# A change to a kernel

A Trainium2 kernel in raw Bass. Each change is traced through the code before it is run; then its result is given, and at the end why.

## The inputs

From the reference program:

~~~python
kernel_name = 'mk_adaln_d1_jaxref_r4_8b40f5'
~~~

The reference program's inputs, by name, type and shape:

~~~text
L0_attn_x: float32 [4, 1024, 256]
L0_attn_Wq: float32 [256, 256]
L0_attn_bq: float32 [256]
L0_attn_Wk: float32 [256, 256]
L0_attn_bk: float32 [256]
L0_attn_Wv: float32 [256, 256]
L0_attn_bv: float32 [256]
L0_ffn_gate_w: float32 [256, 8]
L0_ffn_dense_1_w: float32 [8, 1024, 256]
L0_ffn_dense_1_b: float32 [8, 1024]
L0_ffn_dense_2_w: float32 [8, 256, 512]
L0_ffn_dense_2_b: float32 [8, 256]
L0_c: float32 [4, 256]
L0_wmod: float32 [256, 1536]
~~~

## The kernel

This version passes the check below. Parts that the changes do not touch are left out, as marked.

~~~python
import math
from contextlib import ExitStack
import numpy as np
import concourse.bass as bass
from concourse import mybir
ALU = mybir.AluOpType
ACT = mybir.ActivationFunctionType
F32 = mybir.dt.float32
BF16 = mybir.dt.bfloat16
FP16 = mybir.dt.float16
I32 = mybir.dt.int32
U32 = mybir.dt.uint32
AX_X = mybir.AxisListType.X
P = 128
BATCH, SEQ, D = 4, 1024, 256
TOKENS = BATCH * SEQ
KD = D // P
EXPERTS, HID = 8, 512
KF = HID // P
TOP_K = 2
BLK = 512
NBLK = TOKENS // BLK
TPB = BLK // P
TILES = TOKENS // P
PAIRS = TOKENS * TOP_K
PCOLS = PAIRS // P
SUB = 2
MT = SUB * P
BIG = PAIRS // MT
SMALL = EXPERTS - 1
MOE_TILES = BIG + SMALL
SLOT_COLS = SUB * BIG + SMALL
ROW = 2 * D + 4
OUT_ROWS = TOKENS + SUB * P
EPS_UNIT, EPS_LN = 1e-8, 1e-5
ALPHA, LIMIT = 1.702, 9.0
KEY, VAL, QRY = 0, 1, 2
SX, SW, SH = 8.0, 64.0, 16.0
SUP = SX * SW
GLU_TOP = LIMIT / (1.0 + math.exp(-ALPHA * LIMIT))
XG = 6
# ... lines 42 to 48 stand in the diff
HI, LO = 0, 1
SPLIT = ((HI, HI), (LO, HI), (HI, LO))
WCH = 1024
RE, IM = 0, 1
def subs(t):
    return 1 if t in NARROW else SUB
def rows_to(t):
    return sum(subs(i) for i in range(t))
def col_of(t):
    return SUB * BIG + NARROW.index(t) if t in NARROW else rows_to(t) - sum(n < t for n in NARROW)
def moved(t, ring, first=0):
    return 16 * sum(subs(i) for i in range(first + (t - first) % ring, t + 1, ring))
def psum_plan():
    items = []
    for t in range(-1, NBLK + 2):
        if t + 1 < NBLK:
            items += [("z", t + 1, i) for i in range(6)]
        if t == -1:
            items += [("ny", 0, 0), ("lo", 0, 0)]
        elif t == 0:
            items += [("pre", 0, 0), ("ny", 1, 0), ("row", 0, 0), *(("lo", 1, i) for i in range(4))]
            continue
        elif t < NBLK:
            items.append(("lo", t + 1, 0))
            if t + 1 < NBLK:
                items.append(("ny", t + 1, 0))
        if t < NBLK:
            items.append(("lo", t + 1, 1))
# ... lines 77 to 80 left out
        if t < NBLK:
            items.append(("lo", t + 1, 2))
        if 0 <= t < NBLK:
            items.append(("row", t, 0))
        if t < NBLK:
            items.append(("lo", t + 1, 3))
    return {item: n for n, item in enumerate(items)}, items
def adaln_moe_kernel(nc, x, wqkv, bqkv, gate_w, w1, b1, w2, b2, c_t, wmod, dft, idft, ident, tri, iota, ramp, out):
# ... lines 89 to 97 left out
    with ExitStack() as ctx:
        def sb(name, shape, dt=F32):
            return ctx.enter_context(nc.sbuf_tensor(name, shape, dt))
        def sem(name):
            return ctx.enter_context(nc.semaphore(name))
        def sems(name, n):
            return [sem(f"{name}{i}") for i in range(n)]
        w1_sb = sb("w1_sb", [P, 2, EXPERTS * KD * 2 * HID], FP16)
        w_stage = sb("w_stage", [P, 2, WCH])
        ident_sb = sb("ident_sb", [P, P])
        ident_h = sb("ident_h", [P, P], FP16)
        ident_sw = sb("ident_sw", [P, P])
        ident_neg = sb("ident_neg", [P, P], FP16)
# ... lines 111 to 144 left out
        h2_parts = carve(TPB * D).bitcast(FP16).rearrange("p (j a d) -> p j a d", j=TPB, a=2)
# ... lines 146 to 151 left out
        gate_h = carve(KD * EXPERTS).bitcast(FP16).rearrange("p (a k e) -> p a k e", a=2, k=KD)
# ... lines 153 to 166 left out
        warm = sq.rearrange("p c r n -> p (c r n)")[:, 0:(P + BLK) // 2].bitcast(FP16)
# ... lines 168 to 178 left out
        w2_sb = carve(EXPERTS * KF * D).bitcast(FP16).rearrange("p (a n) -> p a n", a=2)
        xg_raw = carve(XG * SUB * ROW)
        xg = xg_raw.bitcast(FP16).rearrange("p (s u d) -> p s u d", s=XG, u=SUB)
        xg_rows = xg_raw.bitcast(I32).rearrange("p (s u d) -> p s u d", s=XG, u=SUB)
        xg_t = carve(2 * SUB * D).bitcast(FP16).rearrange("p (s c n) -> p s c n", s=2, c=2 * KD)
        gs = carve(SUB * HID).rearrange("p (f n) -> p f n", f=KF)
        vv = carve(2 * SUB * HID).rearrange("p (s f n) -> p s f n", s=2, f=KF)
        hid = carve(2 * SUB * HID).bitcast(FP16).rearrange("p (s a f n) -> p s a f n", s=2, a=2, f=KF)
# ... lines 187 to 195 left out
        te_word = carve(SIX + 1).bitcast(I32)
# ... lines 197 to 201 left out
        tile_e = carve(TE)
        words = carve(SIX + 1)
# ... lines 204 to 208 left out
        hi_hot = carve(SLOT_COLS * PCOLS // 2).bitcast(FP16).rearrange("p (i c) -> p i c", c=PCOLS)
        hi_val = carve(SLOT_COLS * PCOLS // 2).bitcast(FP16).rearrange("p (i c) -> p i c", c=PCOLS)
        PARTS = 4
        PC = PCOLS // PARTS
        in_part = carve(PCOLS // 2).bitcast(FP16)
# ... lines 214 to 217 left out
        lo_hot = carve(P * PCOLS // 2).bitcast(FP16).rearrange("p (i c) -> p i c", c=PCOLS)
        ramp_sb = carve((P + 1) * PCOLS // 2).bitcast(FP16)
# ... lines 220 to 233 left out
        lo16 = carve(PCOLS // 2).bitcast(FP16)
        hi16 = carve(PCOLS // 2).bitcast(FP16)
        small = carve(14 * EXPERTS).rearrange("p (a e) -> p a e", e=EXPERTS)
        base_b = carve(EXPERTS // 2).bitcast(BF16)
        odd_e, room = carve(SMALL), carve(1)
        odd_at = carve(SMALL * EXPERTS).rearrange("p (i e) -> p i e", e=EXPERTS)
# ... lines 240 to 243 left out
        ps = ctx.enter_context(nc.psum_tensor("ps", [P, 8, 512], F32))
        TP, OUT, ROT0 = 0, 2, 4
        def rot(item):
            return ps[:, ROT0 + place[item] % ROT, :]
# ... lines 248 to 265 left out
        (route, w_exp, perm_mm, tiles_ready, w_sub, top_max, top_idx, ramp_in, early_ready, base_ready, late_ready,
         late_mm, rank_mm, lo_made, hi_made, row_made, first_tp, first_x, warm_set) = (
            sem(n) for n in ("route w_exp perm_mm tiles_ready w_sub top_max top_idx ramp_in early_ready base_ready "
# ... lines 269 to 274 left out
        w_lo = sems("w_lo", 2)
        lo_mm, w_hi, gate_split, h2_hi, h2_lo, hid_hi, y_mid = (sem(n) for n in (
            "lo_mm w_hi gate_split h2_hi h2_lo hid_hi y_mid").split())
# ... lines 278 to 286 left out
        def bank_free(e, item):
            n = place[item] - ROT
            if n >= 0:
                kind, t, i = order[n]
                s, v = {"z": (z_ready, 6 * t + i + 1), "ny": (ny_out, 2 * t + 2), "pre": (ny_done, t + 1),
                        "lo": (w_lo[i % 4 // 2], 2 * t + i % 2 + 1),
# ... lines 293 to 295 left out
        W_CHUNKS = W1_CHUNKS + EXPERTS * KF * D // WCH
# ... lines 297 to 300 left out
        def staged(n):
            return w_extra[:, n % 2, :] if stage_of(n) >= 2 else w_stage[:, n % 2, :]
        def arrivals(n):
            return n // 2 + 1 if n < 18 else {9: 1, 10: 10, 11: 2}[n // 2]
        def load_weights(sp, n):
            if n in (18, 19):
                sp.wait_ge(prod_ready, 2 * NBLK)
            elif n >= 20:
                sp.wait_ge(w_lo[n % 2], 2 * (n // 2 - 1))
            elif n >= 2:
                sp.wait_ge(w_lo[n % 2], 2 * (n // 2))
            at = (n if n < W1_CHUNKS else W2_ORDER[n - W1_CHUNKS]) * WCH
            src = (w1 if n < W1_CHUNKS else w2)[:, at:at + WCH]
            sp.dma_start(staged(n), src).then_inc(w_in[stage_of(n)], 16)
        def parts_of(n):
            if n < W1_CHUNKS:
                return [w1_sb[:, a, n * WCH:(n + 1) * WCH] for a in (HI, LO)]
            at = W2_ORDER[n - W1_CHUNKS] * WCH
            return [w2_sb[:, a, at:at + WCH] for a in (HI, LO)]
        @block.sync
        def _(sp):
# ... lines 322 to 375 left out
            for t in range(2, MOE_TILES):
                sp.wait_ge(gathered[t % XG], moved(t, XG))
                sp.wait_ge(up_v, 2 * (t - 1))
                for u in range(subs(t)):
                    sp.dma_start_transpose(xg_t[:, t % 2, :, u * P:(u + 1) * P], xg[:, t % XG, u, 0:2 * D]
                                           ).then_inc(xgt[t % 2], 16)
            for t in range(MOE_TILES - 2, MOE_TILES):
                sp.wait_ge(scattered[t % 2], moved(t, 2))
        @block.tensor
        def _(pe):
            def keep_warm(n, w, cols, bank):
                for _ in range(n):
                    pe.matmul(ps[:, bank, :], w, cols, start=True, stop=True)
            def transform_weights():
                pe.wait_ge(wraw_in, 32)
                for c in range(3):
                    for kd in range(KD):
                        for ke in range(KD):
                            mm = pe.matmul(ps[:, c * KD + kd, 0:NF], wraw[:, c, ke, kd * P:(kd + 1) * P],
# ... lines 395 to 397 left out
            def bias_products():
                pe.wait_ge(bq_in, 32)
                for r in range(3):
                    for ke in range(KD):
                        lhs = dft_sb[:, ke, r * P:(r + 1) * P] if r < 2 else alt_rep
                        mm = pe.matmul(ps[:, 6, 3 * r:3 * r + 3], lhs, bq_sb[:, ke, :],
                                       start=(ke == 0), stop=(ke == KD - 1))
                mm.then_inc(pe_setup, 1)
            def scale_columns():
                pe.wait_ge(sca_in, 16)
                pe.wait_ge(silu_done, 1)
                for w in range(2):
                    for kd in range(KD):
                        for ke in range(KD):
                            at = w * D + kd * P
                            mm = pe.matmul(ps[:, 7, (w * KD + kd) * BATCH:(w * KD + kd + 1) * BATCH],
# ... lines 414 to 416 left out
            def modulation_rows():
                pe.wait_ge(wmod_in, 16)
                for half in range(2):
                    for ke in range(KD):
                        mm = pe.matmul(ps[0:BATCH, OUT + half, :], c_silu[:, ke, :],
# ... lines 422 to 424 left out
            def transpose_rows(src, t, done):
                for k in range(KD):
                    for j in range(TPB):
                        mm = pe.transpose(ps[:, TP + k, j * P:(j + 1) * P], src[:, j, k * P:(k + 1) * P],
# ... lines 429 to 473 left out
            def gate_rows(t):
                pe.wait_ge(h2_lo, t + 1)
                pe.wait_ge(ht_ready, KD * min(t + 4, NBLK))
                for k in range(KD):
                    bank = ps[:, TP + k, :].bitcast(FP16)
                    for a in (HI, LO):
                        for j in range(TPB):
                            mm = pe.transpose(bank[:, a * BLK + j * P:a * BLK + (j + 1) * P],
                                              h2_parts[:, j, a, k * P:(k + 1) * P], ident_h[:])
                    mm.then_inc(tp2_done, 1)
            def gate(t):
                pe.wait_ge(h2t_ready, KD * (t + 1))
                bank_free(pe, ("gate", t, 0))
                for j in range(TPB):
                    n = 0
                    for k in range(KD):
                        cols = h_t[:, k, :].bitcast(FP16)
                        for xa, wa in SPLIT:
                            mm = pe.matmul(rot(("gate", t, 0))[:, j * EXPERTS:(j + 1) * EXPERTS],
                                           cols[:, xa * BLK + j * P:xa * BLK + (j + 1) * P], gate_h[:, wa, k, :],
                                           start=(n == 0), stop=(n == 3 * KD - 1))
                            n += 1
                mm.then_inc(gate_mm, 1)
            def low_piece(t, i):
                if t == 0:
                    pe.wait_ge(gate_split, 4)
                n, at = 2 * t + i // 2, (i % 2) * BLK
                pe.wait_ge(w_hi, n + 1)
                bank_free(pe, ("lo", t, i))
# ... lines 503 to 514 stand in the diff
            def nyquist_row(t):
                pe.wait_ge(ny_done, t + 1)
                bank_free(pe, ("row", t, 0))
                for j in range(TPB):
                    mm = pe.transpose(rot(("row", t, 0))[0:1, j * P:(j + 1) * P], ny_g[:, j:j + 1], ident_sb[:])
                mm.then_inc(row_mm, 1)
            def inverse(t):
                if t == 0:
                    pe.wait_ge(mod_copied, 2)
                if t >= 1:
                    pe.wait_ge(x2_ready, t)
                for j in range(TPB):
                    cols = ps[:, OUT + j // 2, (j % 2) * D:(j % 2 + 1) * D]
# ... lines 528 to 545 left out
            def rank_all():
                pe.wait_ge(w_lo[1], 2 * NBLK + 2)
                pe.wait_ge(base_ready, 1)
                bank = rot(("lo", NBLK, 3)).rearrange("p (e c) -> p e c", e=EXPERTS)
                for at, n, hot, before in ((0, C1, picked, ahead), (C1, C2, picked2, ahead2)):
                    cols = bank[:, :, at:at + n]
# ... lines 552 to 556 left out
            def last_rows(h):
                pe.wait_ge(l_lo, h + 1)
                for k in range(KD):
                    bank = ps[:, TP + k, :].bitcast(FP16)
                    for a in (HI, LO):
                        for j in (2 * h, 2 * h + 1):
                            mm = pe.transpose(bank[:, a * BLK + j * P:a * BLK + (j + 1) * P],
                                              h2_parts[:, j, a, k * P:(k + 1) * P], ident_h[:])
                    mm.then_inc(l_tp, 1)
            def last_gate(h):
                pe.wait_ge(l_ht, KD * (h + 1))
                bank_free(pe, ("gate", LAST, 0))
                for j in (2 * h, 2 * h + 1):
                    n = 0
                    for k in range(KD):
                        cols = h_t[:, k, :].bitcast(FP16)
# ... lines 573 to 578 left out
            def place_pairs():
                pe.wait_ge(l_x2, 2)
                for c in range(PCOLS):
# ... lines 582 to 585 left out
                    mm = pe.matmul(ps[:, OUT, q * P:q * P + SLOT_COLS], lo_hot[:, :, c], hi_val[:, :, c],
# ... lines 587 to 589 left out
            keep_warm(18, warm[:, 0:P], warm[:, P:], 3)
            transform_weights()
            for t in range(-1, NBLK):
                if t == -1:
                    project(0)
                    keep_warm(3, warm[:, 0:P], warm[:, P:], 6)
# ... lines 596 to 624 left out
                if t >= 2:
                    gate(t - 2)
                low_piece(t + 1, 2)
                if t >= 0:
                    nyquist_row(t)
                low_piece(t + 1, 3)
                if t >= 0:
                    inverse(t)
            gate_rows(LAST - 1)
            gate(LAST - 1)
# ... lines 635 to 650 stand in the diff
                                          ident_h[:])
                mm.then_inc(first_tp, 1)
            def up(t, s, e, landed, between=None, wide=MT):
                if landed is None:
                    pe.wait_ge(first_x, t + 1)
                else:
                    pe.wait_ge(xgt[s], landed)
                for half in range(2):
                    for a, freed, done in ((0, gs_ready, up_g), (1, v_ready, up_v)):
                        if not isinstance(t, int) or t >= 1:
                            pe.wait_ge(freed, 2 * t + half - 1)
                        for f in (2 * half, 2 * half + 1):
                            n = 0
                            for k in range(KD):
                                for wa in (HI, LO):
                                    w = w1_sb[:, wa, bass.ds(e * (KD * 2 * HID) + (k * 2 + a) * HID + f * P, P)]
                                    for xa in (HI, LO)[:2 - wa]:
                                        mm = pe.matmul(ps[:, GV + 2 * half + a, (f % 2) * MT:(f % 2) * MT + wide], w,
                                                       xg_t[:, s, xa * KD + k, 0:wide],
# ... lines 670 to 674 left out
            def down(t, s, e, used, parts=SUB):
# ... lines 676 to 678 left out
                for u in range(parts):
                    n = 0
                    for k in range(KF):
                        for wa in (HI, LO):
                            w = w2_sb[:, wa, bass.ds(e * (KF * D) + k * D, D)]
                            for xa in (HI, LO)[:2 - wa]:
                                mm = pe.matmul(ps[:, YB + s, u * D:(u + 1) * D], hid[:, s, xa, k, u * P:(u + 1) * P], w,
                                               start=(n == 0), stop=(n == 3 * KF - 1))
                                n += 1
                mm.then_inc(down_done, 1)
            def experts(n):
                word = pe.value_load(te_word[0:1, bass.ds(n, 1)], min_val=0, max_val=8 ** (XG + 1) - 1)
                return [word >> (3 * m) & 7 for m in range(XG + 1)]
            def six_turns(n, first=False):
                e = experts(n)
                for m in range(XG):
                    t, k = XG * n + m, m + 1
                    arrived = EVEN * n + min(k // 2 * SUB, EVEN) if k % 2 == 0 else ODD * n + k // 2 * SUB
# ... lines 697 to 718 stand in the diff
            nc.scalar.dma_start(c_sb, c_t).then_inc(c_in, 16)
            nc.scalar.dma_start(dft_sb, dft[:, :, 0:NF]).then_inc(wraw_in, 16)
            nc.scalar.dma_start(ident_sb[:], ident).then_inc(ident_in, 16)
            nc.scalar.dma_start(alt_rep, tri[:, 3, :]).then_inc(bq_in, 16)
            nc.scalar.dma_start(bq_sb, bqkv).then_inc(bq_in, 16)
            nc.scalar.dma_start(idft_sb, idft).then_inc(const_in, 16)
            nc.scalar.dma_start(gate_sb, gate_w).then_inc(const_in, 16)
            nc.scalar.dma_start(tri_sb, tri[:, 0:2, :]).then_inc(const_in, 16)
            nc.scalar.dma_start(iota_all[:], iota).then_inc(iota_in, 16)
            act.wait_ge(c_in, 16)
            nc.scalar.activation(c_sig, c_sb, ACT.Sigmoid).then_inc(sig_done, 1)
            def weight_in(n):
                act.wait_ge(pe_setup, n + 1)
                nc.scalar.activation(w_spec[:, n // KD, n % KD, :], ps[:, n, 0:NF], ACT.Copy).then_inc(act_setup, 1)
            def scales_in():
                act.wait_ge(sca_mm, 1)
                nc.scalar.activation(sca_t.rearrange("p w k b -> p (w k b)"), ps[:, 7, 0:4 * BATCH],
                                     ACT.Copy).then_inc(sca_copied, 1)
            def bias_in_columns():
                act.wait_ge(pe_setup, 7)
                nc.scalar.activation(bias_f, ps[:, 6, 0:9], ACT.Copy).then_inc(act_setup, 1)
            def modulation_rows():
                for half in range(2):
                    act.wait_ge(mod_mm, half + 1)
                    nc.scalar.activation(mod_rows[:, 2 * half:2 * half + 2, :],
                                         ps[0:BATCH, OUT + half, :].rearrange("b (m d) -> b m d", m=2),
# ... lines 745 to 757 left out
            def spectra(t):
# ... lines 759 to 761 left out
                for k in range(KD):
# ... lines 763 to 767 left out
                    nc.scalar.activation(h_t[:, k, :], ps[:, TP + k, :], ACT.Identity,
# ... lines 769 to 806 left out
            def gate_rows(t):
                for k in range(KD):
# ... lines 809 to 811 left out
                    nc.scalar.activation(h_t[:, k, :].bitcast(FP16), ps[:, TP + k, :].bitcast(FP16),
                                         ACT.Copy).then_inc(h2t_ready, 1)
            def gate(t):
                act.wait_ge(gate_mm, t + 1)
                nc.scalar.activation(gates[:, t * TPB:(t + 1) * TPB, :],
                                     rot(("gate", t, 0))[:, 0:TPB * EXPERTS].rearrange("p (j e) -> p j e", j=TPB),
                                     ACT.Copy, scale=1.0 / (SX * SW)).then_inc(gate_ready, 1)
            def residual(t):
# ... lines 820 to 822 left out
                nc.scalar.activation(x2, ps[:, OUT:OUT + 2, :].rearrange("p a (j d) -> p (a j) d", d=D),
                                     ACT.Copy).then_inc(x2_ready, 1)
            def split_rows(t):
# ... lines 826 to 831 left out
                nc.scalar.activation(h2_parts[:, :, HI, :], x2, ACT.Copy).then_inc(h2_hi, 1)
            def split_weights(n):
# ... lines 834 to 838 left out
                nc.scalar.activation(parts_of(n)[HI], staged(n), ACT.Copy, scale=SW).then_inc(w_hi, 1)
            def low_piece(t, i):
# ... lines 841 to 843 left out
                nc.scalar.activation(parts_of(2 * t + i // 2)[LO][:, (i % 2) * BLK:(i % 2 + 1) * BLK],
                                     rot(("lo", t, i)), ACT.Copy).then_inc(w_lo[i // 2], 1)
            def low_weights(t):
                act.wait_ge(g_ready, 2 * NBLK)
                for i in range(4):
                    act.wait_ge(lo_mm, 4 * t + i + 1)
                    nc.scalar.activation(parts_of(2 * t + i // 2)[LO][:, (i % 2) * BLK:(i % 2 + 1) * BLK],
                                         ps[:, TP + i % 2, :], ACT.Copy).then_inc(w_lo[i // 2], 1)
            def last_residual(h):
                act.wait_ge(l_idft if h == 0 else idft_done, 1 if h == 0 else NBLK)
                act.wait_ge(nymm, NBLK)
                nc.scalar.activation(x_last[:, 2 * h:2 * h + 2, :],
                                     ps[:, OUT + h, :].rearrange("p (j d) -> p j d", d=D), ACT.Copy).then_inc(l_x2, 1)
# ... lines 857 to 860 left out
            def last_split(h):
# ... lines 862 to 864 left out
                nc.scalar.activation(h2_parts[:, 2 * h:2 * h + 2, HI, :], x2[:, 2 * h:2 * h + 2, :],
                                     ACT.Copy).then_inc(l_hi, 1)
            def last_rows(h):
                for k in range(KD):
                    act.wait_ge(l_tp, KD * h + k + 1)
                    both = [v.bitcast(FP16).rearrange("p (a n) -> p a n", a=2)[:, :, h * 2 * P:(h + 1) * 2 * P]
                            for v in (h_t[:, k, :], ps[:, TP + k, :])]
                    nc.scalar.activation(both[0], both[1], ACT.Copy).then_inc(l_ht, 1)
            def last_gate(h):
                act.wait_ge(l_gate, h + 1)
                at = LAST * TPB + 2 * h
                cols = rot(("gate", LAST, 0))[:, 2 * h * EXPERTS:(2 * h + 2) * EXPERTS]
                nc.scalar.activation(gates[:, at:at + 2, :], cols.rearrange("p (j e) -> p j e", j=2),
                                     ACT.Copy, scale=1.0 / (SX * SW)).then_inc(l_gates, 1)
# ... lines 879 to 885 stand in the diff
                act.wait_ge(g_ready, 2 * (t + 1))
                nc.scalar.activation(prod[0:1, 0, IM, 0:BLK], rot(("row", t, 0))[0:1, :], ACT.Copy).then_inc(row_ready, 1)
            weight_in(0)
            project(0)
            weight_in(1)
            normal_rows(0)
            for n in (2, 3):
                weight_in(n)
            scales_in()
            for n in (4, 5):
# ... lines 896 to 959 left out
            gate(LAST - 1)
            for h in range(2):
                last_rows(h)
                last_gate(h)
            for n in (20, 21):
                split_weights(n)
            act.wait_ge(w_sub, 1)
            nc.scalar.activation(pw_tmp[:, 1, :], pw_tmp[:, 0, :], ACT.Exp).then_inc(w_exp, 1)
            low_weights(9)
            nc.scalar.activation(pcol1[:, 1:2], pcol1[:, 0:1], ACT.Gelu_apprx_sigmoid)
# ... lines 970 to 975 stand in the diff
                    if half == 0 and (not isinstance(t, int) or t >= 1):
                        act.wait_ge(h_ready, t)
                    for f in range(2):
                        ins = nc.scalar.activation(gs[:, 2 * half + f, 0:wide], ps[:, 4 + 2 * half, f * MT:f * MT + wide],
                                                   ACT.Gelu_apprx_sigmoid, scale=1.0 / SUP,
                                                   bias=b1_t[:, bass.ds(e, 1), 0, 2 * half + f])
                    ins.then_inc(gs_ready, 1)
                    if half == 0 and between is not None:
                        between()
            def high(t, s, wide=MT):
                act.wait_ge(h_ready, t + 1)
                if not isinstance(t, int) or t >= 2:
                    act.wait_ge(down_done, t - 1)
                nc.scalar.activation(hid[:, s, HI, :, 0:wide], vv[:, s, :, 0:wide], ACT.Copy,
                                     scale=SH / SUP).then_inc(hid_hi, 1)
            def experts(n):
                word = act.value_load(te_word[0:1, bass.ds(n, 1)], min_val=0, max_val=8 ** (XG + 1) - 1)
                return [word >> (3 * m) & 7 for m in range(XG + 1)]
            def six_turns(n):
                e = experts(n)
                for m in range(XG):
# ... lines 997 to 1012 stand in the diff
                high(t + 1, (t + 1) % 2, wide=P * subs(t + 1))
        @block.vector
        def _(dve):
            V = nc.vector
            V.memset(warm, 0.0).then_inc(warm_set, 1)
            V.memset(eps_col, EPS_LN)
            V.memset(ny_run[:, 0:1], 0.0)
            V.memset(z[:, 0, :, IM, BLK:NB], 0.0).then_inc(ny_zero, 1)
            dve.wait_ge(sig_done, 1)
            V.tensor_tensor(c_silu, c_sb, c_sig, ALU.mult).then_inc(silu_done, 1)
            dve.wait_ge(silu_done, 1)
            def gate_parts():
                dve.wait_ge(ident_in, 16)
                dve.wait_ge(const_in, 48)
                V.tensor_tensor(tri_b[:, 0, :], tri_sb[:, 0, :], ident_sb[:], ALU.subtract)
                V.tensor_copy(tri_b[:, 1, :], tri_sb[:, 1, :])
                V.tensor_copy(ident_h[:], ident_sb[:]).then_inc(gate_split, 1)
                V.tensor_scalar(ident_sw[:], ident_sb[:], SW, None, ALU.mult).then_inc(gate_split, 1)
                V.tensor_scalar(ident_neg[:], ident_sb[:], -1.0, None, ALU.mult).then_inc(gate_split, 1)
                V.tensor_scalar(gate_sb, gate_sb, SW, None, ALU.mult).then_inc(gate_split, 1)
                dve.wait_ge(gate_split, 4)
                V.tensor_copy(gate_h[:, HI], gate_sb).then_inc(gate_split, 1)
                dve.wait_ge(gate_split, 5)
                V.tensor_tensor(gate_h[:, LO], gate_sb, gate_h[:, HI], ALU.subtract).then_inc(gate_split, 1)
# ... lines 1037 to 1073 left out
            def bind(t):
# ... lines 1075 to 1110 left out
                V.tensor_tensor_scan(s_run[:, s, RE, :], prod[:, 0, RE, 0:BLK], prod[:, 1, IM, 0:BLK],
                                     0.0 if first else s_run[:, 1 - s, RE, BLK - 1:BLK],
                                     ALU.add, ALU.subtract).then_inc(scan_ready, 1)
# ... lines 1114 to 1116 left out
            def unbind(t):
# ... lines 1118 to 1126 left out
                V.tensor_tensor(prod[:, 0, IM, 0:BLK], prod[:, 1, RE, 0:BLK], prod[:, 0, IM, 0:BLK], ALU.subtract).then_inc(g_ready, 1)
# ... lines 1128 to 1130 left out
            def low_rows(t):
                dve.wait_ge(h2_hi, t + 1)
                V.tensor_tensor(h2_parts[:, :, LO, :], x2, h2_parts[:, :, HI, :], ALU.subtract).then_inc(h2_lo, 1)
# ... lines 1134 to 1155 left out
            def last_ln2(h):
# ... lines 1157 to 1159 left out
                for j in (2 * h, 2 * h + 1):
                    V.scalar_tensor_tensor(out=x2[:, j, :], in0=x_last[:, j, :], scalar=mv[:, 1, j, 0:1],
                                           in1=mod_bc[:, b, 2, :], op0=ALU.subtract, op1=ALU.mult).then_inc(l_mid, 1)
# ... lines 1163 to 1167 left out
            def last_low(h):
                dve.wait_ge(l_hi, h + 1)
                V.tensor_tensor(h2_parts[:, 2 * h:2 * h + 2, LO, :], x2[:, 2 * h:2 * h + 2, :],
                                h2_parts[:, 2 * h:2 * h + 2, HI, :], ALU.subtract).then_inc(l_lo, 1)
            steps = [0]
            def done(*group):
                for ins in group:
                    ins.then_inc(route, 1)
                steps[0] += len(group)
                dve.wait_ge(route, steps[0])
# ... lines 1178 to 1199 left out
            def ln2_rows(t):
# ... lines 1201 to 1204 left out
                for j in range(TPB):
                    V.scalar_tensor_tensor(out=x2[:, j, :], in0=x2[:, j, :], scalar=mv[:, 1, j, 0:1],
                                           in1=mod_bc[:, b, 2, :], op0=ALU.subtract, op1=ALU.mult).then_inc(h2_mid, 1)
# ... lines 1208 to 1249 left out
            done(V.tensor_scalar(in_part, ramp_c, pcol1[:, 0:1], None, ALU.add),
                 V.tensor_scalar(part_at, iota_sb[:, 0:PARTS], float(P * PC // TOP_K), None, ALU.mult),
                 V.tensor_scalar(near_part.rearrange("p (q h) -> p q h", h=2),
                                 iota_sb[:, 0:PARTS].unsqueeze(2).to_broadcast([P, PARTS, 2]),
                                 float(P * PC // TOP_K), None, ALU.mult))
# ... lines 1255 to 1259 left out
            V.tensor_tensor(pw_tmp[:, 0, :], best[:, :, 1], best[:, :, 0], ALU.subtract).then_inc(w_sub, 1)
# ... lines 1261 to 1265 left out
            done(V.tensor_scalar(count.bitcast(I32), rot(("row", LAST, 0))[:, 0:EXPERTS], float(P - 1), None, ALU.add))
# ... lines 1267 to 1272 left out
            done(V.tensor_tensor(small[:, 7:9, :], small[:, 5:7, :], small[:, 3:5, :], ALU.subtract))
            V.tensor_scalar(base_b, first, float(P), None, ALU.mult).then_inc(base_ready, 1)
            done(V.tensor_scalar(room, upto[:, EXPERTS - 1:EXPERTS], float(SUB * BIG), None, ALU.max))
            done(V.scalar_tensor_tensor(out=lift_e, in0=before, scalar=room, in1=upto, op0=ALU.add, op1=ALU.subtract))
            done(V.scalar_tensor_tensor(out=lift_e, in0=before, scalar=float(SMALL), in1=lift_e, op0=ALU.is_lt,
                                        op1=ALU.mult), V.tensor_scalar(from_e, upto, float(P), None, ALU.mult))
            done(V.tensor_tensor(at_e, lift_e, upto, ALU.add), V.memset(pw_row, 0.0))
            done(V.tensor_scalar(lift_e, lift_e, float(P), None, ALU.mult), V.tensor_tensor(at_e, at_e, odd_f, ALU.mult))
# ... lines 1281 to 1284 left out
            V.tensor_tensor(pw_row[:, :, 1], pw_tmp[:, 1, :], pw_row[:, :, 0], ALU.subtract).then_inc(pw_ready, 1)
            dve.wait_ge(rank_mm, 1)
            counts = rot(("lo", NBLK, 3)).rearrange("p (e c) -> p e c", e=EXPERTS)
# ... lines 1288 to 1294 left out
            done(V.tensor_reduce(rank, sel, AX_X, ALU.add))
# ... lines 1296 to 1298 left out
            done(V.scalar_tensor_tensor(out=lo16, in0=hi16, scalar=-float(P), in1=rank, op0=ALU.mult, op1=ALU.add))
# ... lines 1300 to 1302 left out
            for q in range(PARTS):
                part = slice(q * PC, (q + 1) * PC)
                wide = [P, SLOT_COLS, PC]
                low_hot(q * PC, (q + 1) * PC)
                V.tensor_tensor(hi_hot[:, :, part], ramp_i[:, 0:SLOT_COLS, part],
                                hi16[:, part].unsqueeze(1).to_broadcast(wide), ALU.is_equal).then_inc(hi_made, 1)
                dve.wait_ge(hi_made, q + 1)
                V.tensor_tensor(hi_val[:, :, part], hi_hot[:, :, part],
                                in_part[:, part].unsqueeze(1).to_broadcast(wide), ALU.mult).then_inc(row_made, 1)
            rounds = tile_e.rearrange("p (n m) -> p n m", m=XG)
            spots_at = iota_sb[:, SUB * BIG:SLOT_COLS].unsqueeze(2)
            small_shape = [P, SMALL, EXPERTS]
            done(V.tensor_tensor(te_cmp, iota_sb[:, 0:SLOT_COLS].unsqueeze(2).to_broadcast([P, SLOT_COLS, EXPERTS]),
                                 upto.unsqueeze(1).to_broadcast([P, SLOT_COLS, EXPERTS]), ALU.is_ge),
                 V.tensor_tensor(odd_at, spots_at.to_broadcast(small_shape), at_e.unsqueeze(1).to_broadcast(small_shape),
                                 ALU.is_equal), V.memset(tile_e, 0.0))
# ... lines 1319 to 1325 stand in the diff
            dve.wait_ge(perm_mm, 1)
            quarters = ps[:, OUT, :].rearrange("p (q i) -> p q i", q=PARTS)
            halves = ps[:, OUT, :].rearrange("p (x i) -> p x i", x=2 * PARTS)[:, :, 0:SUB]
            wide = [P, PARTS, SLOT_COLS]
            near = [P, 2 * PARTS, SUB]
            done(V.scalar_tensor_tensor(out=near_at, in0=halves, scalar=1.0,
                                        in1=near_part.unsqueeze(2).to_broadcast(near), op0=ALU.is_ge,
                                        op1=ALU.mult),
                 V.tensor_scalar(near_k, halves, float(P * PC // TOP_K + 1), None, ALU.is_ge))
            done(V.tensor_tensor(near_at, near_at, halves, ALU.add),
                 V.tensor_reduce(near_second, near_k.rearrange("p (q h) i -> p (h i) q", q=PARTS), AX_X, ALU.add))
            done(V.tensor_reduce(near_perm, near_at.rearrange("p (q h) i -> p (h i) q", q=PARTS), AX_X, ALU.add))
# ... lines 1338 to 1343 stand in the diff
                 V.tensor_scalar(placed_k, spots, float(P * PC // TOP_K + 1), None, ALU.is_ge))
            done(V.tensor_tensor(placed, placed, spots, ALU.add),
                 V.tensor_reduce(second, placed_k.rearrange("p q i -> p i q"), AX_X, ALU.add))
            done(V.tensor_reduce(perm[:, 0, :], placed.rearrange("p q i -> p i q"), AX_X, ALU.add))
# ... lines 1348 to 1368 stand in the diff
                                   op0=ALU.add, op1=ALU.add).then_inc(tiles_ready, 1)
            dve.wait_ge(tiles_ready, 4)
# ... lines 1371 to 1381 stand in the diff
                for half in range(2):
                    dve.wait_ge(up_v, 2 * t + half + 1)
                    for f in range(2):
                        ins = V.tensor_scalar(vv[:, s, 2 * half + f, 0:wide], ps[:, 5 + 2 * half, f * MT:f * MT + wide],
                                              b1_t[:, bass.ds(e, 1), 1, 2 * half + f], (LIMIT + 1.0) * SUP,
                                              ALU.add, ALU.min)
                    ins.then_inc(v_ready, 1)
                dve.wait_ge(gs_ready, 2 * t + 2)
                V.tensor_scalar(gs[:, :, 0:wide], gs[:, :, 0:wide], GLU_TOP, None, ALU.min).then_inc(gs_clip, 1)
                dve.wait_ge(gs_clip, t + 1)
                dve.wait_ge(v_ready, 2 * t + 2)
                V.scalar_tensor_tensor(out=vv[:, s, :, 0:wide], in0=vv[:, s, :, 0:wide], scalar=(1.0 - LIMIT) * SUP,
                                       in1=gs[:, :, 0:wide], op0=ALU.max, op1=ALU.mult).then_inc(h_ready, 1)
            def low(t, s, wide=MT):
                dve.wait_ge(hid_hi, t + 1)
                V.scalar_tensor_tensor(out=hid[:, s, LO, :, 0:wide], in0=vv[:, s, :, 0:wide], scalar=SH / SUP,
                                       in1=hid[:, s, HI, :, 0:wide], op0=ALU.mult, op1=ALU.subtract).then_inc(hid_ready, 1)
            def rows_out(t, s, q, e, free, col, at, parts=SUB):
# ... lines 1400 to 1405 left out
                for u in range(parts):
                    V.scalar_tensor_tensor(out=y_sb[:, s, u, :], in0=ps[:, 2 + s, u * D:(u + 1) * D],
                                           scalar=1.0 / (SH * SW), in1=b2_bc[:, bass.ds(e * D, D)],
                                           op0=ALU.mult, op1=ALU.add).then_inc(y_mid, 1)
                for u in range(parts):
                    dve.wait_ge(pw_set, at + u + 1)
                    dve.wait_ge(y_mid, at + u + 1)
                    V.scalar_tensor_tensor(out=y_sb[:, s, u, :], in0=y_sb[:, s, u, :], scalar=pw_now[:, s, u:u + 1],
                                           in1=gains[:, q, u, :], op0=ALU.mult, op1=ALU.mult).then_inc(y_ready, 1)
            def experts(n):
                word = dve.value_load(te_word[0:1, bass.ds(n, 1)], min_val=0, max_val=8 ** (XG + 1) - 1)
                return [word >> (3 * m) & 7 for m in range(XG + 1)]
            def six_turns(n, first=False):
                e = experts(n)
# ... lines 1420 to 1443 stand in the diff
            G = nc.gpsimd
            def low_rows(t):
                pool.wait_ge(h2_hi, t + 1)
                G.tensor_tensor(h2_parts[:, :, LO, :], x2, h2_parts[:, :, HI, :], ALU.subtract).then_inc(h2_lo, 1)
            for t in range(NBLK):
                s, b = t % 2, t // 2
                if t >= 2:
                    pool.wait_ge(all_ready, t + 1)
                    low_rows(t - 2)
                if t >= 1:
# ... lines 1454 to 1486 left out
                    pool.wait_ge(scattered[1 - t % 2], moved(t - 1, 2))
                G.indirect_dma_start(out=out,
                                     out_offset=bass.IndirectOffsetOnAxis(ap=scatter_idx[:, at:at + 1], axis=0),
                                     in_=y_sb[:, t % 2, u, :], in_offset=None, compute_op=ALU.add
                                     ).then_inc(scattered[t % 2], 16)
            pool.wait_ge(tiles_ready, 1)
            pool.wait_ge(pw_out, 16)
            pool.wait_ge(gb_out, 16 * BATCH)
            pool.wait_ge(spare_out, 16)
            pool.wait_ge(x2_out, 16 * NBLK)
# ... lines 1497 to 1503 stand in the diff
                    gather(t, u)
            pool.wait_ge(tiles_ready, 4)
            for t in range(MOE_TILES):
                for u in range(subs(t)):
                    scatter(t, u)
                if t + XG < MOE_TILES:
                    for u in range(subs(t + XG)):
                        gather(t + XG, u)
def constants():
    f32 = np.float32
# ... lines 1514 to 1563 left out
~~~

## The check

Each version is built for the chip and then run in the instruction-level simulator with its race detector on. The run must end, and the outputs must be finite and agree with the reference within bounds. A version can fail by a data race, a semaphore race, a deadlock, NaN or inf, wrong values, a read of memory that it has not written, or a refusal by the build. The simulator fills memory that was never written with NaN and refuses most reads of bytes that still belong to an earlier tile. The race detector takes semaphore waits and drains, with what follows from them, as order. Queue order serves between TensorE's matmuls and transposes, except in the row-tile case below; on another engine it does not order a compute instruction's write after an earlier compute instruction's read, whatever the distance. It also counts as data races, when nothing orders them, two engines on one PSUM bank and 32-partition quadrant, reads included; two matmuls from different row tiles of one tiling mode into one bank and quadrant; and two Pool instructions in which different Q7 cores both read or both write the same 16 partitions, the cores being counted from each operand's start partition. A wait on an engine's compute instruction covers its earlier compute instructions. Most reads of SBUF or PSUM bytes last written under another tensor's name are refused, padding included.

## Change 1, to the kernel above

~~~diff
--- before.py
+++ after.py
@@ -42,7 +42,9 @@
 SIX = MOE_TILES // XG
 TE = XG * (SIX + 2)
 ROUNDS = BIG // XG
-NARROW = (0, 6, 12, 18, 24, 30, 38)
+NARROW = (0, 6, 12, 18, 24, 37, 38)
+FEW = NARROW.index(37)
+LOOPS = FEW - 1
 EVEN, ODD = 2 * SUB + 1, 3 * SUB
 AROUND = EVEN + ODD
 SO_FAR = [0] + [1 + SUB * m for m in range(XG)]
@@ -503,12 +505,14 @@
                 pe.matmul(rot(("lo", t, i)), ident_sw[:], staged(n)[:, at:at + BLK], start=True, stop=False)
                 pe.matmul(rot(("lo", t, i)), ident_neg[:], parts_of(n)[HI][:, at:at + BLK],
                           start=False, stop=True).then_inc(lo_mm, 1)
-            def low_weights(t):
-                for i in range(4):
+            def low_weights(t, pieces=range(4)):
+                for i in pieces:
                     n, at = 2 * t + i // 2, (i % 2) * BLK
                     pe.wait_ge(w_hi, n + 1)
                     if i >= 2:
                         pe.wait_ge(w_lo[0], 2 * t + i - 1)
+                    else:
+                        pe.wait_ge(w_lo[1], 2 * t + i - 1)
                     pe.matmul(ps[:, TP + i % 2, :], ident_sw[:], staged(n)[:, at:at + BLK], start=True, stop=False)
                     pe.matmul(ps[:, TP + i % 2, :], ident_neg[:], parts_of(n)[HI][:, at:at + BLK],
                               start=False, stop=True).then_inc(lo_mm, 1)
@@ -635,16 +639,19 @@
             for h in range(2):
                 last_rows(h)
                 last_gate(h)
+            low_weights(9, (0, 1))
             rank_totals()
             rank_all()
-            low_weights(9)
+            low_weights(9, (2, 3))
+            low_weights(10)
             place_pairs()
-            pe.wait_ge(w_lo[1], 2 * 10)
-            low_weights(10)
+            low_weights(11)
             YB, GV = 2, 4
             def first_rows(t):
                 pe.wait_ge(gathered[t], 16 * subs(t))
-                bank = ps[:, 3 - t, :].bitcast(FP16)
+                if t == 1:
+                    pe.wait_ge(w_lo[1], W_CHUNKS)
+                bank = ps[:, 3 - 2 * t, :].bitcast(FP16)
                 for u in range(subs(t)):
                     for c in range(2 * KD):
                         mm = pe.transpose(bank[:, c * MT + u * P:c * MT + (u + 1) * P], xg[:, t, u, c * P:(c + 1) * P],
@@ -697,22 +704,23 @@
                     up(t + 1, k % 2, e[k], None if first and m == 0 else 16 * arrived, wide=MT if k < XG else P)
                     down(t, m % 2, e[m], None if first and m < 2 else AROUND * n + (SO_FAR[m - 1] if m else -SUB),
                          parts=SUB if m else 1)
-            pe.wait_ge(tiles_ready, 4)
+            pe.wait_ge(tiles_ready, 2)
             e = experts(0)
-            keep_warm(8, ident_h[:], w1_sb[:, HI, 0:BLK], GV + 1)
             first_rows(0)
             keep_warm(3, ident_h[:], w1_sb[:, HI, 0:BLK], GV + 1)
             up(0, 0, e[0], None, between=lambda: first_rows(1), wide=P)
             for i in range(2):
                 pe.wait_ge(w_lo[i], W_CHUNKS)
             six_turns(0, first=True)
-            with pe.Fori(1, ROUNDS) as n:
+            with pe.Fori(1, LOOPS) as n:
                 six_turns(n)
-            for t in range(XG * ROUNDS, MOE_TILES):
+            for t in range(XG * LOOPS, MOE_TILES):
                 if t % XG == 0:
                     e = experts(t // XG)
                 if t + 1 < MOE_TILES:
                     up(t + 1, (t + 1) % 2, e[t % XG + 1], moved(t + 1, 2, 2), wide=P * subs(t + 1))
+                if t == MOE_TILES - 1:
+                    keep_warm(8, ident_h[:], w1_sb[:, HI, 0:BLK], TP)
                 down(t, t % 2, e[t % XG], rows_to(t - 1), parts=subs(t))
         @block.scalar
         def _(act):
@@ -879,7 +887,7 @@
             def first_rows(t):
                 act.wait_ge(first_tp, t + 1)
                 n = P * subs(t)
-                nc.scalar.activation(xg_t[:, t, :, 0:n], ps[:, 3 - t, :].bitcast(FP16).rearrange(
+                nc.scalar.activation(xg_t[:, t, :, 0:n], ps[:, 3 - 2 * t, :].bitcast(FP16).rearrange(
                     "p (c n) -> p c n", c=2 * KD)[:, :, 0:n], ACT.Copy).then_inc(first_x, 1)
             def nyquist_row(t):
                 act.wait_ge(row_mm, t + 1)
@@ -970,6 +978,7 @@
             low_weights(10)
             for n in (22, 23):
                 split_weights(n)
+            low_weights(11)
             def gate_half(t, e, between=None, wide=MT):
                 for half in range(2):
                     act.wait_ge(up_g, 2 * t + half + 1)
@@ -997,16 +1006,16 @@
                     t, wide = XG * n + m, MT if m + 1 < XG else P
                     gate_half(t + 1, e[m + 1], wide=wide)
                     high(t + 1, (m + 1) % 2, wide=wide)
-            act.wait_ge(tiles_ready, 4)
+            act.wait_ge(tiles_ready, 2)
             act.wait_ge(bias_in, 16 * 2)
             e = experts(0)
             first_rows(0)
             gate_half(0, e[0], between=lambda: first_rows(1), wide=P)
             high(0, 0, wide=P)
             six_turns(0)
-            with act.Fori(1, ROUNDS) as n:
+            with act.Fori(1, LOOPS) as n:
                 six_turns(n)
-            for t in range(XG * ROUNDS, MOE_TILES - 1):
+            for t in range(XG * LOOPS, MOE_TILES - 1):
                 if t % XG == 0:
                     e = experts(t // XG)
                 gate_half(t + 1, e[t % XG + 1], wide=P * subs(t + 1))
@@ -1319,7 +1328,7 @@
             done(V.tensor_tensor(odd_at, odd_at, iota_sb[:, 0:EXPERTS].unsqueeze(1).to_broadcast(small_shape), ALU.mult),
                  V.tensor_reduce(col_e, te_cmp, AX_X, ALU.add))
             wide_e = col_e[:, 0:SUB * BIG].rearrange("p (i u) -> p i u", u=SUB)[:, :, 0]
-            loop_e = wide_e[:, 0:(XG - 1) * SIX].rearrange("p (n m) -> p n m", m=XG - 1)
+            loop_e = wide_e[:, 0:(XG - 1) * ROUNDS].rearrange("p (n m) -> p n m", m=XG - 1)
             few_e = col_e[:, SUB * BIG:SLOT_COLS]
             done(*[V.tensor_scalar(spare[:, u:u + 1], pcol, float(TOKENS + u * P + 1), None, ALU.add)
                    for u in range(SUB)])
@@ -1338,6 +1347,20 @@
             done(V.scalar_tensor_tensor(out=near_perm, in0=near_second, scalar=-float(P * PC // TOP_K), in1=near_perm,
                                         op0=ALU.mult, op1=ALU.add))
             V.tensor_scalar(near_idx, near_perm, -1.0, 0.0, ALU.add, ALU.max).then_inc(tiles_ready, 1)
+            done(V.tensor_reduce(odd_e, odd_at, AX_X, ALU.add),
+                 V.tensor_scalar(rounds[:, 0:ROUNDS, 1:XG], loop_e, float(EXPERTS - 1), None, ALU.min),
+                 V.tensor_scalar(tile_e[:, XG * ROUNDS:NARROW[FEW]], wide_e[:, (XG - 1) * ROUNDS:],
+                                 float(EXPERTS - 1), None, ALU.min),
+                 V.scalar_tensor_tensor(out=few_e, in0=few_e, scalar=float(EXPERTS), in1=few_e, op0=ALU.is_lt,
+                                        op1=ALU.mult))
+            done(V.tensor_tensor(rounds[:, 0:ROUNDS, 0], few_e[:, 0:FEW], odd_e[:, 0:FEW], ALU.add),
+                 V.tensor_tensor(tile_e[:, NARROW[FEW]:MOE_TILES], few_e[:, FEW:], odd_e[:, FEW:], ALU.add))
+            done(V.tensor_copy(words, rounds[:, 0:SIX + 1, 0]))
+            for m in range(1, XG):
+                done(V.scalar_tensor_tensor(out=words, in0=rounds[:, 0:SIX + 1, m], scalar=float(8 ** m), in1=words,
+                                            op0=ALU.mult, op1=ALU.add))
+            V.scalar_tensor_tensor(out=te_word, in0=rounds[:, 1:SIX + 2, 0], scalar=float(8 ** XG), in1=words,
+                                   op0=ALU.mult, op1=ALU.add).then_inc(tiles_ready, 1)
             spots = quarters[:, :, 0:SLOT_COLS]
             done(V.scalar_tensor_tensor(out=placed, in0=spots, scalar=1.0, in1=part_at.unsqueeze(2).to_broadcast(wide),
                                         op0=ALU.is_ge, op1=ALU.mult),
@@ -1348,21 +1371,6 @@
             done(V.scalar_tensor_tensor(out=perm[:, 1, :], in0=second, scalar=-float(P * PC // TOP_K),
                                         in1=perm[:, 0, :], op0=ALU.mult, op1=ALU.add))
             V.tensor_scalar(gather_idx, perm[:, 1, :], -1.0, 0.0, ALU.add, ALU.max).then_inc(tiles_ready, 1)
-            done(V.tensor_reduce(odd_e, odd_at, AX_X, ALU.add),
-                 V.tensor_scalar(rounds[:, 0:SIX, 1:XG], loop_e, float(EXPERTS - 1), None, ALU.min),
-                 V.tensor_scalar(rounds[:, SIX, 0:BIG - (XG - 1) * SIX], wide_e[:, (XG - 1) * SIX:],
-                                 float(EXPERTS - 1), None, ALU.min),
-                 V.scalar_tensor_tensor(out=few_e, in0=few_e, scalar=float(EXPERTS), in1=few_e, op0=ALU.is_lt,
-                                        op1=ALU.mult))
-            done(V.tensor_tensor(rounds[:, 0:SIX, 0], few_e[:, 0:SIX], odd_e[:, 0:SIX], ALU.add),
-                 V.tensor_tensor(rounds[:, SIX, MOE_TILES - 1 - XG * SIX:MOE_TILES - XG * SIX], few_e[:, SIX:],
-                                 odd_e[:, SIX:], ALU.add))
-            done(V.tensor_copy(words, rounds[:, 0:SIX + 1, 0]))
-            for m in range(1, XG):
-                done(V.scalar_tensor_tensor(out=words, in0=rounds[:, 0:SIX + 1, m], scalar=float(8 ** m), in1=words,
-                                            op0=ALU.mult, op1=ALU.add))
-            V.scalar_tensor_tensor(out=te_word, in0=rounds[:, 1:SIX + 2, 0], scalar=float(8 ** XG), in1=words,
-                                   op0=ALU.mult, op1=ALU.add).then_inc(tiles_ready, 1)
             done(*[V.tensor_scalar(perm[:, 2, u::SUB], perm[:, 1, u::SUB], 0.0, spare[:, u:u + 1],
                                    ALU.is_equal, ALU.mult) for u in range(SUB)])
             V.scalar_tensor_tensor(out=scatter_idx, in0=perm[:, 1, :], scalar=-1.0, in1=perm[:, 2, :],
@@ -1371,11 +1379,6 @@
             dve.wait_ge(bias_in, 16 * 2)
             V.tensor_scalar(b1_t[:, :, 1, :], b1_t[:, :, 1, :], 1.0, SUP, ALU.add, ALU.mult).then_inc(b1_ready, 1)
             dve.wait_ge(b1_ready, 1)
-            for n in (22, 23):
-                dve.wait_ge(w_hi, n + 1)
-                hi, lo = parts_of(n)
-                V.scalar_tensor_tensor(out=lo, in0=staged(n), scalar=SW, in1=hi,
-                                       op0=ALU.mult, op1=ALU.subtract).then_inc(w_lo[n % 2], 2)
             flat = xg_raw.rearrange("p (s u d) -> p s u d", s=XG, u=SUB)
             gains, weights = flat[:, :, :, D:2 * D], flat[:, :, :, 2 * D:2 * D + 2]
             def hidden(t, s, e, wide=MT):
@@ -1420,24 +1423,30 @@
                 for m in range(XG):
                     t, s, wide = XG * n + m, m % 2, MT if m + 1 < XG else P
                     hidden(t + 1, 1 - s, e[m + 1], wide=wide)
+                    if m == XG - 2:
+                        low(t + 1, 1 - s, wide=wide)
                     free = ODD * n + m // 2 * SUB if s else EVEN * n + max(m // 2 * SUB - 1, 0)
                     rows_out(t, s, m, e[m], None if first and m < 2 else 16 * free,
                              SUB * (XG - 1) * n + SUB * (m - 1) if m else SUB * BIG + n,
                              AROUND * n + SO_FAR[m], parts=SUB if m else 1)
-                    low(t + 1, 1 - s, wide=wide)
+                    if m != XG - 2:
+                        low(t + 1, 1 - s, wide=wide)
             e = experts(0)
             hidden(0, 0, e[0], wide=P)
             low(0, 0, wide=P)
             six_turns(0, first=True)
-            with dve.Fori(1, ROUNDS) as n:
+            with dve.Fori(1, LOOPS) as n:
                 six_turns(n)
-            for t in range(XG * ROUNDS, MOE_TILES):
+            for t in range(XG * LOOPS, MOE_TILES):
                 if t % XG == 0:
                     e = experts(t // XG)
                 if t + 1 < MOE_TILES:
                     hidden(t + 1, (t + 1) % 2, e[t % XG + 1], wide=P * subs(t + 1))
+                ahead_of = t + 1 < MOE_TILES and t + 2 in NARROW + (MOE_TILES,)
+                if ahead_of:
+                    low(t + 1, (t + 1) % 2, wide=P * subs(t + 1))
                 rows_out(t, t % 2, t % XG, e[t % XG], moved(t - 2, 2), col_of(t), rows_to(t), parts=subs(t))
-                if t + 1 < MOE_TILES:
+                if t + 1 < MOE_TILES and not ahead_of:
                     low(t + 1, (t + 1) % 2, wide=P * subs(t + 1))
         @block.gpsimd
         def _(pool):
@@ -1497,7 +1506,7 @@
             pool.wait_ge(h2_out, 16 * NBLK)
             for t in range(XG):
                 if t == 2:
-                    pool.wait_ge(tiles_ready, 2)
+                    pool.wait_ge(tiles_ready, 3)
                 if t >= 3:
                     pool.wait_ge(up_g, t - 2)
                 for u in range(subs(t)):
~~~

### Trace

1. Hunks in order.
 - NARROW becomes (0,6,12,18,24,37,38); FEW and LOOPS are new.
 - PE `low_weights` gains `pieces` and an `else` wait (banks 0 and 1, w_lo, lo_mm).
 - PE calls are reordered; `low_weights(11)` is new; `first_rows(1)` moves from bank 2 to bank 1.
 - PE and ACT wait for `tiles_ready` 2 instead of 4; the loops run to LOOPS; one keep_warm goes and one enters bank TP.
 - ACT `first_rows` follows the bank and gains `low_weights(11)`.
 - DVE builds the expert table before the gather index; the DVE split of chunks 22 and 23 goes.
 - DVE `low` moves ahead of `rows_out` at some turns.
 - Pool waits for `tiles_ready` 3.

2. Constants. PAIRS=8192, MT=256, BIG=32, SMALL=7, MOE_TILES=39, SIX=6, ROUNDS=5, TE=48. FEW=5 and LOOPS=4. Old loop: n=1..4, tail from 30. New loop: n=1..3, tail from 24. The last looped turn is n=3, t=18..23, and its look-ahead tile is 24, narrow, matching `wide=MT if k < XG else P`. The tail runs 24 narrow, 25..36 wide, 37 and 38 narrow, each with `subs(t)`, `moved` and `rows_to`. Seven narrow and 32 wide tiles remain. `col_of(25)` = rows_to(25) − 5 = (5+40) − 5 = 40, which is the wide tile with index 20; tile 37 takes column 69. The counts agree.

3. Does the table put each expert in its tile? `rounds[:, 0:ROUNDS, 1:XG]` takes wide 0..24, so tiles 25..29 get wide 20..24. `tile_e[:, 30:37]` takes `wide_e[:, 25:]`, seven columns for tiles 30..36. `few_e[:, 0:5]` fills tiles 0,6,12,18,24, and `few_e[:, 5:]` fills 37 and 38. Tiles 39..47 keep the earlier `V.memset(tile_e, 0.0)`. `words` reads rounds 0..6 and the last term reads 1..7, inside 8 rounds. The largest word is 8^7−1, under 2^24, so fp32 holds it exactly. Every dependent pair is parted by `done`.

4. The `tiles_ready` order is now near_idx 1, te_word 2, gather_idx 3, scatter_idx 4. All four increments come from the in-order DVE. Pool uses near_idx after 1 and gather_idx after 3; PE and ACT read te_word after 2; the DVE waits for 4. Each value meets its own producer.

5. Which PSUM banks meet the earlier PE start? After te_word the DVE still reads `quarters = ps[:, OUT, :]`, bank 2. A PE write or ACT read of bank 2 then would be a collision by the Trainium skill's PSUM page. `first_rows(0)` uses bank 3. `first_rows(1)` formerly used bank 2; now 3−2=1, on both PE and ACT. `up(0)` writes banks 4..7 and keep_warm bank 5. `down(0)` writes bank 2, but it needs the DVE's `hid_ready`, issued after all placement reads. The collision suspicion closes there.

6. Are banks 4..7 free at `up(0)`? The DVE's reads of the rank totals and counts come before `hi_made`/`row_made`, on which the placement depends, and tiles_ready 2 comes later still from the same DVE. The gate copies feed routing through ACT before that, and the rotated low pieces are covered by `rank_all`'s wait on w_lo[1]. Bank 3's last reader is ACT's `last_residual(1)`, covered by `pe.wait_ge(l_x2, 2)`.

7. Banks 0 and 1 in `low_weights`. For t=9, i=0 the wait is w_lo[1] ≥ 17, i=1 ≥ 18. Sixteen or more of those counts belong to rotating pieces; the transposes of `last_rows` in these banks were drained by `last_gate`'s wait on l_ht. For t=10, i=0: ≥ 19, which is ACT's read of t=9, i=2; i=1: ≥ 20, the read of i=3. For t=11: 21 and 22, again the exact preceding readers. For i=2, 3 the wait w_lo[0] ≥ 2t+1, 2t+2 names the same t's i=0, 1. `first_rows(1)` waits w_lo[1] ≥ W_CHUNKS = 16+8 = 24, the last read of bank 1.

8. Do the sums still arrive? w_lo gets two per chunk; twelve chunks per semaphore give 24. The removed DVE increments of 2 for chunks 22 and 23 are replaced by four ACT increments. lo_mm runs to 48, and ACT's `low_weights(11)` waits 45..48. The increments now come from ACT alone.

9. Can the new PE order deadlock? Pieces 0 and 1 of t=9 need w_hi ≥ 19; the split of 18 is in left-out lines before ACT's 20 and 21. Pieces 2 and 3 need ACT's `low_weights(9)`, behind `w_sub`; that DVE increment precedes the totals and needs the gates. `low_weights(10)` before placement needs split 20 and 21, which ACT runs earlier. `low_weights(11)` needs split 22 and 23; their loads wait w_lo ≥ 20, met after t=9. Their slot was chunk 18 and 19's, whose matmuls those counts cover. ACT then waits for PE past placement, while the DVE no longer waits on w_hi. No cycle appears.

10. What did the removed DVE wait on w_hi cover? The DVE's first expert write is to vv, after `up_v`; PE reached that through `first_x`, an ACT instruction behind all its low pieces. The order survives by that path.

11. Does earlier `low` break? At m=4, `low(t+1)` waits `hid_hi` t+2, so ACT's `high(t+1)`, which needs `down_done` ≥ t, meaning down(t−1), already issued by PE. The LO half is therefore free, and `hidden(t+1)` ran first. `down(t+1)` still has its own wait on output rows, `rows_to(t)` in the tail. Tail cases t=35, 36, 37 satisfy `ahead_of`, each calling `low` once; t=38 calls none. `rows_out` needs down(t), whose `low(t)` came a turn earlier.

12. SBUF under the early start: ACT may write xg_t and gs while the DVE still works on placed, second, perm and the scatter index. Whether these carves overlay each other is decided in left-out lines (187 to 243), so no overlap is shown. Pool already wrote xg slots 0 and 1 after tiles_ready 1. ACT reads column 0 of b1_t while the DVE writes column 1, disjoint elements.

13. The new keep_warm at t=38 writes bank 0, whose last ACT read is covered by the w_lo[0] ≥ 24 wait; its operands are long written. All new operands are forms already legal: fp32 identity matmuls, an ACT read of PSUM.

14. Weighing: no fault follows from the printed lines. The riskiest new access is `first_rows` beside the DVE's reads of bank 2, closed by `ps[:, 3 - 2 * t, :]` with the W_CHUNKS wait. What remains is a possible race in unseen carve overlays. The forecast is a pass.

Verdict before the run: it passes the check (chance of passing: 75 in 100).

### Result

The version passed the check. It also gave the right result on a Trainium2 chip.

## Why change 1 passed

A near version failed with a semaphore race:

~~~text
SemaphoreRace: PE (I-13685) waits for semaphore $228 xgt0 >= 400, which can be met by SP (I-274) (incremented it to 400) and also by SP (I-275) (incremented it to 416): on hardware the wait may pass after either.
~~~

From that version to this one:

~~~diff
--- before.py
+++ after.py
@@ -45,4 +45,5 @@
 NARROW = (0, 6, 12, 18, 24, 37, 38)
 FEW = NARROW.index(37)
+LOOPS = FEW - 1
 EVEN, ODD = 2 * SUB + 1, 3 * SUB
 AROUND = EVEN + ODD
@@ -712,7 +713,7 @@
                 pe.wait_ge(w_lo[i], W_CHUNKS)
             six_turns(0, first=True)
-            with pe.Fori(1, ROUNDS) as n:
+            with pe.Fori(1, LOOPS) as n:
                 six_turns(n)
-            for t in range(XG * ROUNDS, MOE_TILES):
+            for t in range(XG * LOOPS, MOE_TILES):
                 if t % XG == 0:
                     e = experts(t // XG)
@@ -1013,7 +1014,7 @@
             high(0, 0, wide=P)
             six_turns(0)
-            with act.Fori(1, ROUNDS) as n:
+            with act.Fori(1, LOOPS) as n:
                 six_turns(n)
-            for t in range(XG * ROUNDS, MOE_TILES - 1):
+            for t in range(XG * LOOPS, MOE_TILES - 1):
                 if t % XG == 0:
                     e = experts(t // XG)
@@ -1435,7 +1436,7 @@
             low(0, 0, wide=P)
             six_turns(0, first=True)
-            with dve.Fori(1, ROUNDS) as n:
+            with dve.Fori(1, LOOPS) as n:
                 six_turns(n)
-            for t in range(XG * ROUNDS, MOE_TILES):
+            for t in range(XG * LOOPS, MOE_TILES):
                 if t % XG == 0:
                     e = experts(t // XG)
~~~

It could most easily have broken where the looped turns end. `six_turns` is written for a narrow tile after every sixth: its last look-ahead uses `wide=MT if k < XG else P` and the count `EVEN * n + min(k // 2 * SUB, EVEN)`. The new NARROW drops 30 and adds 37, so this pattern holds only through tile 24.

`LOOPS = FEW - 1` is 4, so `pe.Fori(1, LOOPS)` ends at n=3. Its last look-ahead is tile 24 and waits 16·(15+5)=320. SP's even tiles 2 to 24 are 12 with 4 narrow, so 20 transposes, also 320. Tile 30 falls to the tail, whose `moved(30, 2, 2)` is 16·26=416.

The near version kept ROUNDS=5. At n=4, k=6, PE waited 16·(20+5)=400 for tile 30, but `subs(30)` is 2, so SP's transposes raise xgt0 to 400 and then 416. Those are exactly the message's numbers; that its two SP instructions are tile 30's pair is likely, since it names no tile. In the kernel before the change, 30 in NARROW made 400 the full count.

The rule, that on a semaphore which only DMAs raise an increment which a `wait_ge` did not count must be ordered after the wait or after the increments that it counted, is the check's; the message reports a breach of it. The Trainium skill's DMA page gives the chip side: DMAs in flight that share a semaphore can fill each other's count.

The trace in hindsight. Step 2 decided it, by matching look-ahead tile 24 to `wide=MT if k < XG else P`. It never computed `arrived`, the wait that broke in the near version, and step 14 ranked the bank change of `first_rows` as the main risk instead.

Step 13 is false twice. "covered by the w_lo[0] ≥ 24 wait": bank 0's last reader is piece i=2 of t=11, which raises w_lo[1] to 23, so the w_lo[1] ≥ 24 wait covers it. "fp32 identity matmuls": `ident_neg` and `ident_h` are FP16.

Steps 5, 6, 9 and 12 rest partly on left-out lines: the waits of `down` and `place_pairs`, the split of chunk 18, and the carve layout. The pass settles step 12's overlay doubt for the simulator's checker.

To carry over. When a list of irregular tiles changes under a loop whose waits assume a fixed pattern, compute the last looped trip's look-ahead count and compare it with the producer's increments for that very tile.
